# Two adaLN blocks: pooled attention, quantised FFN, selective scan, routed experts

A Trainium2 kernel in raw Bass, and a series of changes to it. Each change is traced through the code, then its result is given.

The kernel runs two transformer-like layers on 4 batches of 512 tokens held in `x_tok`: pooled attention and an FFN quantised in blocks of 16, then a two-layer selective scan and a routed expert stage. Each engine has its own instruction stream in one block, and named semaphores carry every dependency between streams. `Chain` orders dependent instructions inside one engine by marking an instruction and waiting for its count. Many buffers have two or four slots picked by `b % 2` or `n % 4`, and counted waits such as `after(dve, q["m_lo"], b - 3)` guard their reuse. In the scan stage each layer has its own semaphore set, `sems[l]`, so its counts start from zero.

## The inputs

The reference program's inputs, by name, type and shape:

~~~text
L0_attn_hidden_states: float32 [4, 512, 128]
L0_attn_Wq: float32 [128, 128]
L0_attn_bq: float32 [128]
L0_attn_Wqa: float32 [128, 16]
L0_attn_bqa: float32 [16]
L0_attn_Wk: float32 [128, 128]
L0_attn_bk: float32 [128]
L0_attn_Wka: float32 [128, 16]
L0_attn_bka: float32 [16]
L0_attn_Wt: float32 [128, 128]
L0_attn_bt: float32 [128]
L0_ffn_w_gate: float32 [352, 128]
L0_ffn_w_up: float32 [352, 128]
L0_ffn_w_down: float32 [128, 352]
L0_c: float32 [4, 128]
L0_wmod: float32 [128, 768]
L1_attn_W_in: float32 [2, 512, 128]
L1_attn_conv_w: float32 [2, 256, 4]
L1_attn_conv_b: float32 [2, 256]
L1_attn_W_x: float32 [2, 40, 256]
L1_attn_W_dt: float32 [2, 256, 8]
L1_attn_b_dt: float32 [2, 256]
L1_attn_A_log: float32 [2, 256, 16]
L1_attn_D: float32 [2, 256]
L1_attn_W_out: float32 [2, 128, 256]
L1_ffn_router_w: float32 [8, 128]
L1_ffn_w1: float32 [8, 128, 512]
L1_ffn_b1: float32 [8, 512]
L1_ffn_w2: float32 [8, 512, 128]
L1_ffn_b2: float32 [8, 128]
L1_c: float32 [4, 128]
L1_wmod: float32 [128, 768]
~~~

## The kernel

This version passes the check below. Parts that the changes do not touch are left out, as marked.

~~~python
from contextlib import ExitStack
import numpy as np
import concourse.bass as bass
from concourse import mybir
ALU = mybir.AluOpType
ACT = mybir.ActivationFunctionType
AX = mybir.AxisListType.X
F32 = mybir.dt.float32
BF16 = mybir.dt.bfloat16
U32 = mybir.dt.uint32
P = 128
B, S, D = 4, 512, 128
TB = S // P
NT = B * TB
T = B * S
H = 16
DH = D // H
SCALE = 1.0 / DH ** 0.5
LN_EPS = 1e-5
GATE_MIN = 0.25
FF = 352
QB = 16
QMAX = 6.0
ROUND = 2.0 ** 22
ROUND_LOW = 2.0 ** 22 + 1.0
TIE_DOWN = 1.0 - 2.0 ** -24
L = 2
DI = 2 * D
IC = DI // P
NS = 16
KC = 4
DR = 8
E = 8
HID = 512
HC = HID // P
CAP = max(1, int(S * 2.0 / E) + 1)
V_CT = 0
V_BQ = V_CT + 2 * B
V_BK = V_BQ + 1
V_BQA = V_BK + 1
V_BKA = V_BQA + 1
V_CW = V_BKA + 1
V_CB = V_CW + L * IC * KC
V_BDT = V_CB + L * IC
V_AL = V_BDT + L * IC
V_DV = V_AL + L * IC * NS
NV = V_DV + L * IC
def turns(engine, count):
    yield 0
    with engine.Fori(1, count) as i:
        yield i
def after(engine, semaphore, value):
    if not isinstance(value, int) or value > 0:
        engine.wait_ge(semaphore, value)
class Chain:
    def __init__(self, engine, sem):
        self.engine, self.sem, self.count = engine, sem, 0
    def mark(self, ins):
        ins.then_inc(self.sem, 1)
        self.count += 1
        return self.count
    def need(self, value):
        self.engine.wait_ge(self.sem, value)
    def link(self, ins):
        self.need(self.mark(ins))
def adaln_kernel(nc, x_in, vecs_in, bt_in, b2_in, w_mod_in, w_attn_in, w_ffn_in, w_in_in, w_x_in, w_dt_in,
                 w_out_in, w_router_in, b1_in, w1_in, w2_in, out):
    with ExitStack() as ctx:
        def sb(name, shape, dt=F32):
            return ctx.enter_context(nc.sbuf_tensor(name, shape, dt))
        def sem(name):
            return ctx.enter_context(nc.semaphore(name))
        ps = ctx.enter_context(nc.psum_tensor("ps", [P, 8, 512], F32))
        ident = sb("ident", [P, P])
        ones = sb("ones", [P, P])
        vecs = sb("vecs", [P, NV])
        eps = sb("eps", [P, 1])
        bt_row = sb("bt_row", [1, D])
        w_mod = sb("w_mod", [P, 2, 6 * D])
        w_attn = sb("w_attn", [P, 5, D])
        x_tok = sb("x_tok", [P, NT, D])
        xn = sb("xn", [P, NT, D])
        hT = sb("hT", [P, T])
        silu_c = sb("silu_c", [P, 2 * B])
        mod_cols = sb("mod_cols", [P, 6, B])
        gates = sb("gates", [P, 4, B, D])
        shift_b = sb("shift_b", [P, B, D])
# ... lines 88 to 93 left out
        tmpA = sb("tmpA", [P, 4096])
        tmpB = sb("tmpB", [P, 4096])
        gate_abs = tmpA[:, 0:4 * B * D].rearrange("p (g b d) -> p g b d", g=4, b=B)
        gate_sign = tmpA[:, 4 * B * D:8 * B * D].rearrange("p (g b d) -> p g b d", g=4, b=B)
        mqT, mkT = tmpA[:, 0:T], tmpA[:, T:2 * T]
        soft = tmpB[:, 0:T].rearrange("p (b s) -> p b s", b=B)
        weighted = tmpB[:, T:T + 512]
        wk_pooled = tmpB[:, T + 512:T + 1024].rearrange("p (b d) -> p b d", b=B)
        wt_pooled = tmpB[:, T + 1024:T + 1536].rearrange("p (b d) -> p b d", b=B)
        bt_gate = sb("bt_gate", [1, B, D])
        sc4 = sb("sc4", [P, 16, B])
        NQW = 6 * D + FF
        w_ffn = sb("w_ffn", [P, NQW])
        q_mag = sb("q_mag", [P, NQW])
        q_amax = sb("q_amax", [P, NQW // QB])
        q_scale = sb("q_scale", [P, 3, NQW // QB])
        q_inv = sb("q_inv", [P, 3, NQW // QB])
        big = sb("big", [P, 2 * IC * T])
        wgT = big[:, 0:2 * FF].rearrange("p (i f) -> p i f", i=2)
# ... lines 113 to 121 left out
        KD = [P, P, FF - 2 * P]
        def x_flat(b):
            return x4[:, b % 2, :, :].rearrange("p t d -> p (t d)")
        def hid_flat(pair):
            return hid[:, pair % 2, :, :].rearrange("p t f -> p (t f)")
# ... lines 127 to 135 left out
        SP = S + KC - 1
        XD, DTP = [4, 5], 6
# ... lines 138 to 154 left out
        DT_AT = [4, 8, 12]
        LAG = 3
        YS, BB, CB, OUT = [0, 2], [4, 5], 6, 7
        BE = B * E
        SLOTS = CAP - 1
# ... lines 160 to 197 left out
        ACC, SLOT, GATE, XG, HH, YY, XL, HL = range(8)
# ... lines 199 to 202 left out
        mod_raw = sem("mod_raw")
        mod_abs = sem("mod_abs")
        mod_done = sem("mod_done")
        stat_ready, std_ready, xn_ready = sem("stat_ready"), sem("std_ready"), sem("xn_ready")
        norm_tr, hT_ready = sem("norm_tr"), sem("hT_ready")
        a_mq, a_mqT, a_mk, a_mkT = (sem(n) for n in ("a_mq", "a_mqT", "a_mk", "a_mkT"))
        a_score, a_bias, a_exp_s, a_pooled = (sem(n) for n in ("a_score", "a_bias", "a_exp_s", "a_pooled"))
        a_out, a_x = sem("a_out"), sem("a_x")
        ld_ffn = sem("ld_ffn")
        nmr_ready = sem("nmr_ready")
        q_x, q_h = ({n: sem(f"{n}_{of}") for n in ("q_scale", "q_divided", "q_mag", "q_rounded", "q_done")}
                    for of in ("x", "h"))
        f_wtr, f_wT, f_wd, f_xn, f_h = (sem(n) for n in ("f_wtr", "f_wT", "f_wd", "f_xn", "f_h"))
        f_tr, f_xqT, f_gu, f_silu, f_hid = (sem(n) for n in ("f_tr", "f_xqT", "f_gu", "f_silu", "f_hid"))
        f_htr, f_hqT, f_down, f_x = (sem(n) for n in ("f_htr", "f_hqT", "f_down", "f_x"))
        ld_mamba = sem("ld_mamba")
        a_exp, a_ready = sem("a_exp"), sem("a_ready")
        LN = ["m_in", "m_u0", "m_z", "m_conv", "m_u", "m_xd", "m_dtl", "m_hi", "m_r1", "m_mid", "m_lo", "m_dtp",
              "m_abs", "m_pos", "m_ln", "m_dt", "m_dtu", "c_bb", "c_cb", "c_da", "c_cs", "c_bm", "c_scan", "c_hc", "c_sum", "c_y",
# ... lines 222 to 238 left out
        def vec(col, n=1):
            return vecs[:, col:col + n]
        @block.sync
        def _(sp):
            sp.dma_start(vecs[:], vecs_in).then_inc(ld_vec, 16)
            sp.dma_start(w_mod[:], w_mod_in).then_inc(ld_mod, 16)
            sp.dma_start(x_tok[:], x_in).then_inc(ld_x, 16)
            sp.dma_start(w_attn[:], w_attn_in).then_inc(ld_attn, 16)
            sp.dma_start(bt_row[:], bt_in).then_inc(ld_bt, 16)
            sp.dma_start(w_ffn[:], w_ffn_in).then_inc(ld_ffn, 16)
            for dst, src in ((w_in, w_in_in), (w_x, w_x_in), (w_dt, w_dt_in), (w_out, w_out_in)):
# ... lines 250 to 258 left out
            for b in range(B):
                sp.wait_ge(e_x, b + 1)
                sp.dma_start(out[:, b * TB:(b + 1) * TB, :], x_tok[:, b * TB:(b + 1) * TB, :]).then_inc(stored, 16)
            sp.wait_ge(stored, 16 * B)
        @block.gpsimd
        def _(pool):
            chain = Chain(pool, pool_chain)
            nc.gpsimd.memset(ones[:], 1.0).then_inc(consts, 1)
            nc.gpsimd.memset(eps[:], LN_EPS).then_inc(consts, 1)
            pool.wait_ge(consts, 2)
            nc.gpsimd.affine_select(out=ident[:], in_=ones[:], compare_op=ALU.is_equal, fill=0.0, base=0,
                                    pattern=[[-1, P]], channel_multiplier=1).then_inc(consts, 1)
            nc.gpsimd.iota(slot_no[:], pattern=[[1, P]], base=1, channel_multiplier=0, allow_small_or_imprecise_dtypes=True)
            nc.gpsimd.iota(slot_of[:], pattern=[[0, 1]], base=1, channel_multiplier=1, allow_small_or_imprecise_dtypes=True)
            nc.gpsimd.memset(row_sel[:], 0.0).then_inc(consts, 1)
            for part in range(3):
                pool.wait_ge(consts, 4 + part)
                nc.gpsimd.affine_select(out=row_sel[:], in_=row_sel[:], compare_op=ALU.not_equal, fill=1.0,
                                        base=-2 * NS * part, pattern=[[-1, 2 * NS], [0, P]],
                                        channel_multiplier=1).then_inc(consts, 1)
            def blocks(ap):
                return ap.rearrange("p (n q) -> p n q", q=QB)
            def divide(q, k, buf, slot):
                n = buf.shape[1] // QB
                pool.wait_ge(q["q_scale"], k + 1)
                nc.gpsimd.tensor_tensor(blocks(buf), blocks(buf), q_inv[:, slot, 0:n].unsqueeze(2).to_broadcast([P, n, QB]),
                                        ALU.mult).then_inc(q["q_divided"], 1)
            def rescale(q, k, buf, mag, slot):
                n = buf.shape[1] // QB
                pool.wait_ge(q["q_rounded"], k + 1)
                nc.gpsimd.tensor_tensor(blocks(buf), blocks(mag), q_scale[:, slot, 0:n].unsqueeze(2).to_broadcast([P, n, QB]),
                                        ALU.mult).then_inc(q["q_done"], 1)
            def modulate_x(b):
                pool.wait_ge(f_xn, b + 1)
                chain.link(nc.gpsimd.tensor_tensor(x4[:, b % 2, :, :], x4[:, b % 2, :, :],
                                                   scale_b[:, b, :].unsqueeze(1).to_broadcast([P, TB, D]), ALU.mult))
                nc.gpsimd.tensor_tensor(x4[:, b % 2, :, :], x4[:, b % 2, :, :],
                                        shift_b[:, b, :].unsqueeze(1).to_broadcast([P, TB, D]), ALU.add).then_inc(f_h, 1)
            divide(q_x, 0, w_ffn[:], 0)
            rescale(q_x, 0, w_ffn[:], q_mag[:], 0)
            modulate_x(0)
            divide(q_x, 1, x_flat(0), 0)
            rescale(q_x, 1, x_flat(0), mag_x, 0)
            pool.wait_ge(f_wT, 3)
            for b in range(B):
                for k, n in enumerate(KD):
                    ins = nc.gpsimd.tensor_tensor(wd_gated[0:n, b, k, :], wdT[0:n, k, :], gates[0:n, 1, b, :], ALU.mult)
                ins.then_inc(f_wd, 1)
            modulate_x(1)
            for pair in range(2 * B + 1):
                b = pair // 2
                if pair % 2 == 0 and b + 1 < B:
                    divide(q_x, b + 2, x_flat(b + 1), 0)
                if pair < 2 * B:
                    divide(q_h, pair, hid_flat(pair), 1 + pair % 2)
                if pair:
                    rescale(q_h, pair - 1, hid_flat(pair - 1), mag_h[:, (pair - 1) % 2, :], 1 + (pair - 1) % 2)
                if pair % 2 == 0 and b + 1 < B:
                    rescale(q_x, b + 2, x_flat(b + 1), mag_x, 0)
                if pair % 2 and b + 2 < B:
                    modulate_x(b + 2)
            for l in range(L):
                q = sems[l]
                def dt_times_u(b):
                    pool.wait_ge(q["m_dt"], b + 1)
                    nc.gpsimd.tensor_tensor(dtuT[:, b, :, :], dtT[:, b, :, :], uT[:, b, :, :], ALU.mult).then_inc(q["m_dtu"], 1)
                dt_times_u(0)
                for b in turns(pool, B):
                    for n in range(NS):
                        at = NS * b + n
                        pool.wait_ge(q["c_scan"], at + 1)
                        pool.wait_ge(q["c_cs"], at + 1)
                        after(pool, q["c_sum"], at - 3)
                        nc.gpsimd.tensor_tensor(hc[:, n % 4, :, :], hs[:, n % 2, :, :],
                                                c_row[:, n % 4, :].unsqueeze(1).to_broadcast([P, IC, S]),
                                                ALU.mult).then_inc(q["c_hc"], 1)
                        if isinstance(b, int) and n in DT_AT:
                            dt_times_u(1 + DT_AT.index(n))
            pool.wait_ge(m_x, B)
            nc.gpsimd.iota(token_no, pattern=[[1, S]], base=0, channel_multiplier=0,
                           allow_small_or_imprecise_dtypes=True).then_inc(consts, 1)
            chain.link(nc.gpsimd.affine_select(out=own_batch[:], in_=ones[0:BE, 0:B], compare_op=ALU.is_ge, fill=0.0,
                                               base=0, pattern=[[-E, B]], channel_multiplier=1))
# ... lines 342 to 344 left out
        def _(act):
            act.wait_ge(ld_vec, 16)
            nc.scalar.activation(silu_c[:], vec(V_CT, 2 * B), ACT.Silu).then_inc(c_ready, 1)
            act.wait_ge(mod_raw, 3)
            nc.scalar.activation(gate_abs, gates[:], ACT.Abs, scale=2.0).then_inc(mod_abs, 1)
            act.wait_ge(stat_ready, NT)
            act.wait_ge(consts, 3)
            nc.scalar.activation(std[:], mv[:, :, 1], ACT.Sqrt, bias=eps[:, 0:1]).then_inc(std_ready, 1)
            def magnitudes(q, k, buf, mag):
                act.wait_ge(q["q_divided"], k + 1)
                nc.scalar.activation(mag, buf, ACT.Abs, scale=ROUND).then_inc(q["q_mag"], 1)
            for b in range(B):
                act.wait_ge(norm_tr, b + 1)
                act.wait_ge(mod_done, 1)
                nc.scalar.activation(hT[:, b * S:(b + 1) * S], ps[:, b, :], ACT.Identity, bias=mod_cols[:, 0, b:b + 1],
                                     scale=mod_cols[:, 1, b:b + 1]).then_inc(hT_ready, 1)
# ... lines 361 to 373 left out
            act.wait_ge(f_wtr, 1)
            nc.scalar.copy(wgT, ps[:, 0:2, 0:FF]).then_inc(f_wT, 1)
            nc.scalar.copy(wdT[:, 0:2, :], ps[:, 2, 0:2 * P].rearrange("p (k d) -> p k d", k=2)).then_inc(f_wT, 1)
            nc.scalar.copy(wdT[0:KD[2], 2, :], ps[0:KD[2], 2, 2 * P:3 * P]).then_inc(f_wT, 1)
            act.wait_ge(stat_ready, 2 * NT)
# ... lines 379 to 388 left out
            def evacuate_x(b):
                act.wait_ge(f_tr, b + 1)
                after(act, f_gu, 2 * (b - 1))
                nc.scalar.copy(xqT[:, b % 2, :], ps[:, 0, :]).then_inc(f_xqT, 1)
            def evacuate_hidden(pair):
                act.wait_ge(f_htr, pair + 1)
                after(act, f_down, pair - 1)
                src = ps[:, 5:7, 0:3 * P].rearrange("p t (k n) -> p t k n", k=3)
                nc.scalar.copy(hqT[:, pair % 2, :, 0:2, :], src[:, :, 0:2, :])
                nc.scalar.copy(hqT[0:KD[2], pair % 2, :, 2, :], src[0:KD[2], :, 2, :]).then_inc(f_hqT, 1)
            normalise_x(0)
            normalise_x(1)
# ... lines 401 to 419 left out
            evacuate_hidden(2 * B - 1)
            act.wait_ge(stat_ready, 3 * NT)
            nc.scalar.activation(std[:], mv[:, :, 1], ACT.Sqrt, bias=eps[:, 0:1]).then_inc(std_ready, 1)
            for b in range(B):
# ... lines 424 to 426 left out
            for l in range(L):
# ... lines 428 to 431 left out
                for b in range(B + 2):
                    if b >= 2:
                        k = b % 2
                        act.wait_ge(q["m_xd"], b - 1)
                        after(act, q["m_dtp"], b - 2)
                        nc.scalar.copy(dt_low, ps[2 * NS:2 * NS + DR, XD[k], :]).then_inc(q["m_dtl"], 1)
                        nc.scalar.copy(bc_parts[0:2 * NS, b - 2, :], ps[0:2 * NS, XD[k], :]).then_inc(q["m_hi"], 1)
                    if b < B:
                        act.wait_ge(q["m_in"], 2 * b + 1)
                        act.wait_ge(pad_ready, l + 1)
                        after(act, q["m_conv"], IC * (b - 1))
                        nc.scalar.copy(u_pad[:, b % 2, :, KC - 1:SP], ps[:, 0:2, :]).then_inc(q["m_u0"], 1)
                        after(act, q["m_u"], IC * (b - 1))
                        for i in range(IC):
                            ins = nc.scalar.activation(conv[:, b % 2, i, :], ps[:, i, :], ACT.Identity,
                                                       scale=vec(V_CW + (l * IC + i) * KC + KC - 1))
                        ins.then_inc(q["m_u0"], 1)
                    if b >= 2:
                        act.wait_ge(q["m_r1"], b - 1)
                        after(act, q["m_lo"], b - 3)
                        nc.scalar.copy(bc_mid[:, k, :], bc_rest[:, k, :]).then_inc(q["m_mid"], 1)
                        nc.scalar.copy(bc_parts[2 * NS:4 * NS, b - 2, :], bc_rest[:, k, :]).then_inc(q["m_mid"], 1)
                    if 0 < b <= B:
                        for i in range(IC):
                            act.wait_ge(q["m_conv"], IC * (b - 1) + i + 1)
                            nc.scalar.activation(uT[:, b - 1, i, :], conv[:, (b - 1) % 2, i, :], ACT.Silu,
                                                 bias=vec(V_CB + l * IC + i)).then_inc(q["m_u"], 1)
                    if b < B:
                        act.wait_ge(q["m_in"], 2 * b + 2)
                        nc.scalar.activation(zT[:, b, :, :], ps[:, 2:4, :], ACT.Silu).then_inc(q["m_z"], 1)
                    if b >= 2:
# ... lines 463 to 471 left out
                def softplus_log(b):
                    act.wait_ge(q["m_abs"], b + 1)
                    nc.scalar.activation(splus[:, b, :, :], splus[:, b, :, :], ACT.Exp, scale=-1.0).then_inc(q["m_ln"], 1)
                    act.wait_ge(q["m_ln"], 2 * b + 1)
                    nc.scalar.activation(splus[:, b, :, :], splus[:, b, :, :], ACT.Ln, bias=1.0).then_inc(q["m_ln"], 1)
# ... lines 477 to 479 left out
                for b in turns(act, B):
                    for n in range(NS):
# ... lines 482 to 486 left out
                        after(act, q["c_hc"], at - 3)
                        nc.scalar.copy(c_row[:, n % 4, :], ps[:, CB, :]).then_inc(q["c_cs"], 1)
                        for i in range(IC):
                            ins = nc.scalar.activation(da[:, n % 2, i, 1:S], dtT[:, b, i, 1:S], ACT.Exp,
                                                       scale=a_neg[:, l, i, n:n + 1])
                        ins.then_inc(q["c_da"], 1)
                        if isinstance(b, int) and n + 2 in DT_AT:
                            softplus_log(1 + DT_AT.index(n + 2))
            act.wait_ge(stat_ready, 4 * NT)
            nc.scalar.activation(std[:], mv[:, :, 1], ACT.Sqrt, bias=eps[:, 0:1]).then_inc(std_ready, 1)
            for b in range(B):
# ... lines 498 to 515 left out
            def expert_gelu(at, e):
                act.wait_ge(e_h, at + 1)
                after(act, e_y, at)
                for c in range(HC):
                    ins = nc.scalar.activation(gelu[:, c, :], ps[:, HH, c * P:(c + 1) * P], ACT.Gelu,
                                               bias=b1[:, e * HC + c:e * HC + c + 1])
                ins.then_inc(e_g, 1)
            def slot_outputs(at, e):
                act.wait_ge(e_y, at + 1)
                after(act, e_scatter, at - 1)
                nc.scalar.copy(y_slots[:, e % 2, :], ps[:, YY, 0:D]).then_inc(e_ye, 1)
# ... lines 527 to 548 left out
        def _(pe):
            def modulation():
                pe.wait_ge(c_ready, 1)
                pe.wait_ge(ld_mod, 16)
                for b in range(B):
                    nc.tensor.matmul(ps[:, b, :], silu_c[:, b:b + 1].to_broadcast([P, P]), w_mod[:, 0, 2 * D:6 * D],
                                     start=True, stop=True).then_inc(mod_mm, 1)
                for i, (layer, j) in enumerate([(0, 0), (0, 1), (1, 0), (1, 1), (1, 3), (1, 4)]):
                    mm = nc.tensor.matmul(ps[:, 4, i * B:(i + 1) * B], w_mod[:, layer, j * D:(j + 1) * D],
# ... lines 558 to 565 left out
            def project(bank, sem_, lhsT, rhs):
                nc.tensor.matmul(ps[:, bank, :], lhsT, rhs, start=True, stop=True).then_inc(sem_, 1)
            modulation()
            pe.wait_ge(consts, 3)
            for b in range(B):
                pe.wait_ge(xn_ready, TB * (b + 1))
                pe.wait_ge(mod_done, 1)
                for j in range(TB):
                    mm = nc.tensor.transpose(ps[:, b, j * P:(j + 1) * P], xn[:, b * TB + j, :], ident[:])
# ... lines 575 to 583 left out
                project(4 + b, a_score, w_attn[:, 1, :], mqT[:, b * S:(b + 1) * S])
            for b in range(B):
                pe.wait_ge(a_pooled, b + 1)
                pe.wait_ge(a_mkT, b + 1)
                pe.wait_ge(a_exp_s, b + 1)
                project(4 + b, a_score, wk_pooled[:, b, :], mkT[:, b * S:(b + 1) * S])
            for b in range(B):
                pe.wait_ge(a_pooled, B + b + 1)
                for j in range(TB):
                    nc.tensor.matmul(ps[:, b, j * P:(j + 1) * P], mqT[:, (b * TB + j) * P:(b * TB + j + 1) * P],
                                     wt_pooled[:, b, :], start=True, stop=False)
                    mm = nc.tensor.matmul(ps[:, b, j * P:(j + 1) * P], ones[0:1, :], bt_gate[:, b, :],
                                          start=False, stop=True)
                mm.then_inc(a_out, 1)
            pe.wait_ge(q_x["q_done"], 1)
            pe.wait_ge(a_x, B)
            for i in range(2):
                for k, n in enumerate(KD):
                    nc.tensor.transpose(ps[:, i, k * P:k * P + n], w_ffn[0:n, (3 * i + k) * D:(3 * i + k + 1) * D],
                                        ident[0:n, 0:n])
            for k, n in enumerate(KD):
                mm = nc.tensor.transpose(ps[0:n, 2, k * P:(k + 1) * P], w_ffn[:, 6 * D + k * P:6 * D + k * P + n], ident[:])
            mm.then_inc(f_wtr, 1)
            def transpose_x(b):
                pe.wait_ge(q_x["q_done"], b + 2)
                after(pe, f_xqT, b)
                pe.wait_ge(f_wT, 3)
                for j in range(TB):
                    mm = nc.tensor.transpose(ps[:, 0, j * P:(j + 1) * P], x4[:, b % 2, j, :], ident[:])
                mm.then_inc(f_tr, 1)
# ... lines 614 to 697 left out
                def add_state(at, n):
                    half = n // (NS // 2)
                    pe.wait_ge(q["c_hc"], at + 1)
                    for i in range(IC):
                        mm = nc.tensor.matmul(ps[:, YS[half] + i, :], ident[:], hc[:, n % 4, i, :],
                                              start=(n % (NS // 2) == 0), stop=(n % (NS // 2) == NS // 2 - 1))
                    mm.then_inc(q["c_sum"], 1)
                def project_out():
                    for i in range(IC):
                        mm = nc.tensor.matmul(ps[:, OUT, :], w_out[:, l, i, :], y_sb[:, i, :], start=(i == 0),
                                              stop=(i == IC - 1))
                    mm.then_inc(q["c_out"], 1)
# ... lines 710 to 773 left out
            def rows(at, e):
                after(pe, e_place, at)
                nc.tensor.matmul(ps[:, SLOT, :], row_sel[0:BE, bass.ds(at, 1), :].rearrange("p r n -> p (r n)"), slot_rows,
                                 start=True, stop=True)
                nc.tensor.matmul(ps[:, GATE, :], row_sel[:, bass.ds(at, 1), :].rearrange("p r n -> p (r n)"), gate_parts,
                                 start=True, stop=True).then_inc(e_rows, 1)
            def hidden(at, e):
                pe.wait_ge(e_xg, at + 1)
                after(pe, e_g, at)
                for c in range(HC):
                    mm = nc.tensor.matmul(ps[:, HH, c * P:(c + 1) * P], w1[:, e, c * P:(c + 1) * P], xg[:, e % 2, :],
                                          start=True, stop=True)
                mm.then_inc(e_h, 1)
            def outputs(at, e):
                pe.wait_ge(e_g, at + 1)
                after(pe, e_ye, at)
                for c in range(HC):
                    mm = nc.tensor.matmul(ps[:, YY, 0:D], gelu[:, c, :], w2[:, e, c, :], start=(c == 0), stop=(c == HC - 1))
                mm.then_inc(e_y, 1)
# ... lines 793 to 808 left out
            def last_hidden(experts):
                pe.wait_ge(last_act, 1)
                for e in experts:
                    for c in range(HC):
                        mm = nc.tensor.matmul(ps[:, HL, (e * HC + c) * B:(e * HC + c + 1) * B], w1[:, e, c * P:(c + 1) * P],
                                              xl[:, :, e], start=True, stop=True)
                mm.then_inc(last_pe, 1)
            def last_outputs(experts):
                pe.wait_ge(last_act, 2)
                for e in experts:
                    for c in range(HC):
                        mm = nc.tensor.matmul(ps[:, XL, e * B:(e + 1) * B], w2[:, e, c, :], hl[:, e * HC + c, :],
                                              start=(c == 0), stop=(c == HC - 1))
                mm.then_inc(last_pe, 1)
# ... lines 823 to 858 left out
        def _(dve):
            v = nc.vector
            chain = Chain(dve, dve_chain)
            def layer_norm_stats():
                for t in range(NT):
                    m = chain.mark(v.bn_stats(stats[:, t, :], x_tok[:, t, :]))
                for t in range(NT):
                    chain.need(m - NT + 1 + t)
                    v.bn_aggr(mv[:, t, :], stats[:, t, :]).then_inc(stat_ready, 1)
            def normalise(turn):
                dve.wait_ge(std_ready, turn)
                chain.link(v.reciprocal(rstd[:], std[:]))
                for t in range(NT):
                    v.tensor_scalar(xn[:, t, :], x_tok[:, t, :], mv[:, t, 0:1], rstd[:, t:t + 1], ALU.subtract,
                                    ALU.mult).then_inc(xn_ready, 1)
            def scales(q, buf, slot):
                n = buf.shape[1] // QB
                chain.link(v.tensor_reduce(q_amax[:, 0:n], buf.rearrange("p (n q) -> p n q", q=QB), AX, ALU.max,
                                           apply_absolute_value=True))
                chain.link(v.tensor_scalar(q_scale[:, slot, 0:n], q_amax[:, 0:n], 1.0 / QMAX, 1e-12, ALU.mult, ALU.max))
                chain.link(v.reciprocal(q_inv[:, slot, 0:n], q_scale[:, slot, 0:n]))
                v.tensor_scalar(q_inv[:, slot, 0:n], q_inv[:, slot, 0:n], TIE_DOWN, None, ALU.mult).then_inc(q["q_scale"], 1)
            def round_fp4(q, k, buf, mag):
                dve.wait_ge(q["q_divided"], k + 1)
                dve.wait_ge(q["q_mag"], k + 1)
                chain.link(v.scalar_tensor_tensor(buf, mag, ROUND_LOW, buf, ALU.max, ALU.add))
                v.scalar_tensor_tensor(mag, mag, ROUND_LOW, buf, ALU.max, ALU.subtract).then_inc(q["q_rounded"], 1)
            v.memset(da[:, :, :, 0:1], 0.0).then_inc(decay_zero, 1)
            dve.wait_ge(ld_x, 16)
# ... lines 888 to 890 left out
            v.tensor_scalar(scale_b[:], ps[:, 0:B, 2 * D:3 * D], 1.0, None, ALU.add)
            v.tensor_copy(gates[:, 0, :, :], ps[:, 0:B, 0:D]).then_inc(mod_raw, 1)
            v.tensor_copy(gates[:, 1, :, :], ps[:, 0:B, 3 * D:4 * D]).then_inc(mod_raw, 1)
            chain.link(v.tensor_copy(mod_cols[:], ps[:, 4, 0:6 * B].rearrange("p (i b) -> p i b", i=6)))
            for i in (1, 3, 5):
                chain.link(v.tensor_scalar(mod_cols[:, i, :], mod_cols[:, i, :], 1.0, None, ALU.add))
            dve.wait_ge(mod_mm, B + 6 + 2)
            v.tensor_copy(gates[:, 2:4, :, :].rearrange("p g b d -> p g (b d)"), ps[:, 5:7, :]).then_inc(mod_raw, 1)
            dve.wait_ge(mod_raw, 3)
            chain.link(v.tensor_scalar(gate_sign, gates[:], 0.0, 0.5, ALU.is_ge, ALU.subtract))
            dve.wait_ge(mod_abs, 1)
            chain.link(v.scalar_tensor_tensor(gates[:].rearrange("p g b d -> p (g b d)"),
                                              gate_abs.rearrange("p g b d -> p (g b d)"), 2 * GATE_MIN,
                                              gate_sign.rearrange("p g b d -> p (g b d)"), ALU.max, ALU.mult))
            dve.wait_ge(ld_vec, 16)
            chain.link(v.tensor_scalar(sc4[:, 0, 0:2], vec(V_BQA, 2), SCALE, None, ALU.mult))
            dve.wait_ge(ld_bt, 16)
            chain.link(v.tensor_tensor(bt_gate[:], bt_row[:].unsqueeze(1).to_broadcast([1, B, D]), gates[0:1, 0, :, :],
                                       ALU.mult))
            v.memset(sc4[:, 1, :], 0.0).then_inc(mod_done, 1)
            normalise(1)
            dve.wait_ge(ld_ffn, 16)
            scales(q_x, w_ffn[:], 0)
            for b in range(B):
                dve.wait_ge(a_mk, b + 1)
                v.tensor_scalar(mkT[:, b * S:(b + 1) * S], ps[:, b, :], vec(V_BK), None, ALU.add).then_inc(a_mkT, 1)
            def pool_heads(k, src, at):
                for b in range(B):
# ... lines 919 to 923 left out
                v.tensor_scalar(sc4[:, at + 1, :], sc4[:, at, :], -1.0, sc4[:, 0, k:k + 1],
                                ALU.mult, ALU.add).then_inc(a_bias, 1)
                for b in range(B):
                    dve.wait_ge(a_exp_s, k * B + b + 1)
# ... lines 928 to 936 left out
                                ALU.mult).then_inc(a_pooled, 1)
            pool_heads(1, mkT, 8)
            chain.link(v.tensor_tensor(sc4[:, 14, :], sc4[:, 13, :], sc4[:, 6, :], ALU.mult))
            for b in range(B):
                chain.link(v.scalar_tensor_tensor(wt_pooled[:, b, :], w_attn[:, 4, :], sc4[:, 14, b:b + 1], ident[:],
                                                  ALU.mult, ALU.add))
                v.tensor_tensor(wt_pooled[:, b, :], wt_pooled[:, b, :], gates[:, 0, b, :], ALU.mult).then_inc(a_pooled, 1)
            for b in range(B):
                dve.wait_ge(a_out, b + 1)
                xb = x_tok[:, b * TB:(b + 1) * TB, :].rearrange("p t d -> p (t d)")
                v.tensor_tensor(xb, xb, ps[:, b, :], ALU.add).then_inc(a_x, 1)
            dve.wait_ge(a_x, B)
            layer_norm_stats()
            dve.wait_ge(std_ready, 2)
            chain.link(v.reciprocal(rstd[:], std[:]))
            v.scalar_tensor_tensor(nmr[:], mv[:, :, 0], -1.0, rstd[:], ALU.mult, ALU.mult).then_inc(nmr_ready, 1)
            def scales_x(b):
                dve.wait_ge(f_h, b + 1)
                dve.wait_ge(q_x["q_done"], b + 1)
                scales(q_x, x_flat(b), 0)
            def add_down(pair):
                dve.wait_ge(f_down, pair + 1)
                xh = x_tok[:, 2 * pair:2 * pair + 2, :]
                v.tensor_tensor(xh, xh, ps[:, 7, 0:2 * P].rearrange("p (t d) -> p t d", t=2), ALU.add).then_inc(f_x, 1)
            scales_x(0)
            round_fp4(q_x, 1, x_flat(0), mag_x)
# ... lines 963 to 986 left out
            for l in range(L):
                q = sems[l]
                if l:
                    dve.wait_ge(sems[0]["c_scan"], B * NS)
                    dve.wait_ge(sems[0]["c_y"], B)
                v.memset(u_pad[:, :, :, 0:KC - 1], 0.0).then_inc(pad_ready, 1)
                for b in range(B + 2):
                    if b >= 2:
                        k = b % 2
                        dve.wait_ge(q["m_hi"], b - 1)
                        after(dve, q["m_mid"], 2 * (b - 3))
                        after(dve, q["m_lo"], b - 3)
                        v.tensor_tensor(bc_rest[:, k, :], ps[0:2 * NS, XD[k], :], bc_parts[0:2 * NS, b - 2, :],
                                        ALU.subtract).then_inc(q["m_r1"], 1)
                    if b < B:
                        dve.wait_ge(q["m_u0"], 2 * b + 2)
                        marks = [0] * IC
                        for tap in range(KC - 1):
                            for i in range(IC):
                                if tap:
# ... lines 1007 to 1011 left out
                                    marks[i] = chain.mark(ins)
                                else:
                                    ins.then_inc(q["m_conv"], 1)
                    if b >= 2:
                        dve.wait_ge(q["m_dtp"], b - 1)
                        for i in range(IC):
                            ins = v.tensor_scalar(dtT[:, b - 2, i, :], ps[:, DTP + i, :], vec(V_BDT + l * IC + i), 0.0,
                                                  ALU.add, ALU.max)
                        ins.then_inc(q["m_pos"], 1)
                        dve.wait_ge(q["m_mid"], 2 * (b - 1))
                        v.tensor_tensor(bc_parts[4 * NS:6 * NS, b - 2, :], bc_rest[:, k, :], bc_mid[:, k, :],
                                        ALU.subtract).then_inc(q["m_lo"], 1)
                if l == 0:
                    dve.wait_ge(a_exp, 1)
                    v.tensor_scalar(a_neg[:], a_neg[:], -1.0, None, ALU.mult).then_inc(a_ready, 1)
                def softplus(b):
                    dve.wait_ge(q["m_ln"], 2 * b + 2)
                    dve.wait_ge(q["m_pos"], b + 1)
                    v.tensor_tensor(dtT[:, b, :, :], dtT[:, b, :, :], splus[:, b, :, :], ALU.add).then_inc(q["m_dt"], 1)
                softplus(0)
                def first_half(b):
                    dve.wait_ge(q["c_sum"], NS * b + NS // 2)
                    after(dve, q["c_out"], b)
                    for i in range(IC):
                        ins = v.scalar_tensor_tensor(y_sb[:, i, :], uT[:, b, i, :], vec(V_DV + l * IC + i),
                                                     ps[:, YS[0] + i, :], ALU.mult, ALU.add)
                    ins.then_inc(y_part, 1)
                def add_halves(b):
                    dve.wait_ge(q["c_sum"], NS * b)
                    dve.wait_ge(y_part, 2 * B * l + 2 * b - 1)
                    v.tensor_tensor(y_sb[:], y_sb[:], ps[:, YS[1]:YS[1] + IC, :], ALU.add).then_inc(y_part, 1)
                def gate_y(b):
                    dve.wait_ge(y_part, 2 * B * l + 2 * b)
                    v.tensor_tensor(y_sb[:], y_sb[:], zT[:, b - 1, :, :], ALU.mult).then_inc(q["c_y"], 1)
                def store_h(b):
                    dve.wait_ge(q["c_out"], b)
                    cols = slice((b - 1) * S, b * S) if isinstance(b, int) else bass.ds((b - 1) * S, S)
                    if l == 0:
                        v.tensor_copy(h1T[:, cols], ps[:, OUT, :]).then_inc(q["c_h"], 1)
                    else:
                        v.tensor_tensor(h1T[:, cols], hT[:, cols], ps[:, OUT, :], ALU.add).then_inc(q["c_h"], 1)
                for b in turns(dve, B):
                    for n in range(NS):
# ... lines 1055 to 1060 left out
                        v.tensor_tensor(dbu[:, k, :, :], dtuT[:, b, :, :],
                                        ps[:, BB[k], :].unsqueeze(1).to_broadcast([P, IC, S]), ALU.mult).then_inc(q["c_bm"], 1)
                        dve.wait_ge(q["c_bm"], at + 1)
                        dve.wait_ge(q["c_da"], at + 1)
                        after(dve, q["c_hc"], at - 1)
                        v.tensor_tensor_scan(hs[:, k, :, :].rearrange("p i s -> p (i s)"),
                                             da[:, k, :, :].rearrange("p i s -> p (i s)"),
                                             dbu[:, k, :, :].rearrange("p i s -> p (i s)"), 0.0, ALU.mult,
                                             ALU.add).then_inc(q["c_scan"], 1)
                        if isinstance(b, int) and n + 1 in DT_AT:
                            softplus(1 + DT_AT.index(n + 1))
# ... lines 1072 to 1127 left out
            def load_batch(b):
                after(dve, e_gather, E * b)
                after(dve, e_xg, E * b)
                v.tensor_copy(xn_b, xn[:, bass.ds(b * TB, TB), :])
                v.tensor_copy(mod_b[:], mod_cols[:, 4:6, bass.ds(b, 1)].rearrange("p i b -> p (i b)")).then_inc(e_batch, 1)
            def add_batch(b):
                dve.wait_ge(e_sum, b)
                v.tensor_tensor(gated_sum, ps[:, ACC, :].rearrange("p (t d) -> p t d", t=TB),
                                gates[:, 3, bass.ds(b - 1, 1), :].to_broadcast([P, TB, D]), ALU.mult).then_inc(e_drain, 1)
                dve.wait_ge(e_drain, b)
                xb = x_tok[:, bass.ds((b - 1) * TB, TB), :]
                v.tensor_tensor(xb, xb, gated_sum, ALU.add).then_inc(e_x, 1)
            def one_hot_rows(at, e):
                dve.wait_ge(e_rows, at + 1)
                dve.wait_ge(e_gate_rows, at + 1)
                after(dve, e_scatter, at - 1)
                v.scalar_tensor_tensor(place[:, e % 2, :], ps[:, SLOT, :], slot_of[:, 0:1], gate_rows, ALU.is_equal,
                                       ALU.mult).then_inc(e_place, 1)
            load_batch(0)
            dve.wait_ge(e_mid, 2)
            v.tensor_tensor(gate_parts[2 * BE:3 * BE, :], gate_rest, gate_mid, ALU.subtract).then_inc(e_lo, 1)
            v.scalar_tensor_tensor(end_w[BE:2 * BE, :], slot_be, float(CAP), end_w[0:BE, :], ALU.is_equal,
                                   ALU.mult).then_inc(e_end, 1)
            for b in turns(dve, B):
                for e in range(E):
# ... lines 1153 to 1156 left out
                    v.tensor_tensor(pick[:, e % 2, :, :], slot_tok[:, :, bass.ds(at, 1)].to_broadcast([P, TB, P]),
                                    slot_no[:].unsqueeze(1).to_broadcast([P, TB, P]), ALU.is_equal).then_inc(e_pick, 1)
                    if e or not isinstance(b, int):
                        one_hot_rows(at - 1, (e - 1) % E)
                    if e == 2 and not isinstance(b, int):
                        add_batch(b)
                    if e == 3 and isinstance(b, int):
                        dve.wait_ge(last_pe, 3)
                        v.tensor_tensor(hl, ps[:, HL, 0:BE * HC].rearrange("p (f b) -> p f b", b=B),
                                        b1[:].unsqueeze(2).to_broadcast([P, E * HC, B]), ALU.add).then_inc(l_b1, 1)
                    if e == 6 and isinstance(b, int):
                        dve.wait_ge(last_pe, 5)
                        v.tensor_copy(yl, ps[:, XL, 0:BE].rearrange("p (e b) -> p b e", e=E)).then_inc(l_yT, 1)
                    if e == 7 and isinstance(b, int):
                        dve.wait_ge(last_pe, 6)
                        dve.wait_ge(consts, 9)
                        v.tensor_tensor(end_rhs[BE:2 * BE, :, :], ps[0:BE, HL, 0:P].unsqueeze(1).to_broadcast([BE, B, D]),
                                        own_batch[:].unsqueeze(2).to_broadcast([BE, B, D]), ALU.mult).then_inc(l_end, 1)
            one_hot_rows(B * E - 1, E - 1)
            add_batch(B)
def _layout(x):
# ... lines 1178 to 1186 left out
    b2 = np.zeros((B, E, B, D), np.float32)
    for b in range(B):
        b2[b, :, b, :] = f("L1_ffn_b2")
    b2 = b2.reshape(B * E, B, D)
    pad = lambda w: np.concatenate([w, np.zeros((3 * P - FF, D), w.dtype)]).reshape(3, P, D).transpose(1, 0, 2)
    order = np.concatenate([np.arange(DR, DR + 2 * NS), np.arange(DR)])
    return {
        "x_in": f("L0_attn_hidden_states").reshape(NT, P, D).transpose(1, 0, 2),
        "vecs_in": np.concatenate(vecs, axis=1),
        "bt_in": f("L0_attn_bt").reshape(1, D),
        "b2_in": b2,
        "w_mod_in": np.stack([f("L0_wmod"), f("L1_wmod")], axis=1),
        "w_attn_in": np.stack([f("L0_attn_Wq"), heads(f("L0_attn_Wqa")), f("L0_attn_Wk"), heads(f("L0_attn_Wka")),
                               f("L0_attn_Wt")], axis=1),
        "w_ffn_in": np.concatenate([pad(f("L0_ffn_w_gate")).reshape(P, -1), pad(f("L0_ffn_w_up")).reshape(P, -1),
                                    f("L0_ffn_w_down")], axis=1),
        "w_in_in": f("L1_attn_W_in").transpose(2, 0, 1),
        "w_x_in": f("L1_attn_W_x")[:, order].reshape(L, DR + 2 * NS, IC, P).transpose(3, 0, 2, 1),
        "w_dt_in": f("L1_attn_W_dt").transpose(2, 0, 1),
# ... lines 1206 to 1211 left out
def kernel(**inputs):
# ... lines 1213 to 1216 left out
    args = {n: nc.dram_tensor(n, a.shape, mybir.dt.from_np(a.dtype), kind="ExternalInput").ap()
            for n, a in arrays.items()}
    out = nc.dram_tensor("out", (P, NT, D), F32, kind="ExternalOutput").ap()
# ... lines 1220 to 1223 left out
~~~

## The check

Each version is built for the chip and then run in the instruction-level simulator with its race detector on. The run must end, and the outputs must be finite and agree with the reference within bounds. A version can fail by a data race (a PSUM bank conflict among them), a semaphore race, a deadlock, NaN or inf, wrong values, a read of memory that it has not written, or a refusal by the build. The simulator fills memory that was never written with NaN and refuses most reads of bytes that still belong to an earlier tile.

## Change 1, to the kernel above

~~~diff
--- before.py
+++ after.py
@@ -322,6 +322,15 @@
                 def dt_times_u(b):
                     pool.wait_ge(q["m_dt"], b + 1)
                     nc.gpsimd.tensor_tensor(dtuT[:, b, :, :], dtT[:, b, :, :], uT[:, b, :, :], ALU.mult).then_inc(q["m_dtu"], 1)
+                for b in range(B):
+                    k = b % 2
+                    pool.wait_ge(q["m_r1"], b + 1)
+                    nc.gpsimd.tensor_copy(bc_mid[:, k, :], bc_rest[:, k, :]).then_inc(q["m_mid"], 1)
+                    nc.gpsimd.tensor_copy(bc_parts[2 * NS:4 * NS, b, :], bc_rest[:, k, :]).then_inc(q["m_mid"], 1)
+                    pool.wait_ge(q["m_mid"], 2 * (b + 1))
+                    nc.gpsimd.tensor_tensor(bc_parts[4 * NS:6 * NS, b, :], bc_rest[:, k, :], bc_mid[:, k, :],
+                                            ALU.subtract).then_inc(q["m_lo"], 1)
+                    pool.wait_ge(q["m_lo"], b + 1)
                 dt_times_u(0)
                 for b in turns(pool, B):
                     for n in range(NS):
@@ -446,11 +455,6 @@
                             ins = nc.scalar.activation(conv[:, b % 2, i, :], ps[:, i, :], ACT.Identity,
                                                        scale=vec(V_CW + (l * IC + i) * KC + KC - 1))
                         ins.then_inc(q["m_u0"], 1)
-                    if b >= 2:
-                        act.wait_ge(q["m_r1"], b - 1)
-                        after(act, q["m_lo"], b - 3)
-                        nc.scalar.copy(bc_mid[:, k, :], bc_rest[:, k, :]).then_inc(q["m_mid"], 1)
-                        nc.scalar.copy(bc_parts[2 * NS:4 * NS, b - 2, :], bc_rest[:, k, :]).then_inc(q["m_mid"], 1)
                     if 0 < b <= B:
                         for i in range(IC):
                             act.wait_ge(q["m_conv"], IC * (b - 1) + i + 1)
@@ -994,7 +998,6 @@
                     if b >= 2:
                         k = b % 2
                         dve.wait_ge(q["m_hi"], b - 1)
-                        after(dve, q["m_mid"], 2 * (b - 3))
                         after(dve, q["m_lo"], b - 3)
                         v.tensor_tensor(bc_rest[:, k, :], ps[0:2 * NS, XD[k], :], bc_parts[0:2 * NS, b - 2, :],
                                         ALU.subtract).then_inc(q["m_r1"], 1)
@@ -1018,9 +1021,6 @@
                             ins = v.tensor_scalar(dtT[:, b - 2, i, :], ps[:, DTP + i, :], vec(V_BDT + l * IC + i), 0.0,
                                                   ALU.add, ALU.max)
                         ins.then_inc(q["m_pos"], 1)
-                        dve.wait_ge(q["m_mid"], 2 * (b - 1))
-                        v.tensor_tensor(bc_parts[4 * NS:6 * NS, b - 2, :], bc_rest[:, k, :], bc_mid[:, k, :],
-                                        ALU.subtract).then_inc(q["m_lo"], 1)
                 if l == 0:
                     dve.wait_ge(a_exp, 1)
                     v.tensor_scalar(a_neg[:], a_neg[:], -1.0, None, ALU.mult).then_inc(a_ready, 1)
~~~

The change moves the two copies that fill `bc_mid` and `bc_parts[2 * NS:4 * NS]`, and the subtraction into `bc_parts[4 * NS:6 * NS]`, to `pool`, and drops one `m_mid` wait on `dve`. Two things are to be checked: whether `bc_rest` is rewritten only after both copies and the subtraction have read it, and whether `pool` can always reach its `m_r1` waits without a cycle among the engines.

In its turn `b`, `dve` writes `bc_rest[:, k, :]` for batch `b - 2`; that half last held batch `b - 4`. The write stands behind `after(dve, q["m_lo"], b - 3)`. `pool` adds one to `m_lo` per batch, so `b - 3` covers the subtractions of batches 0 to `b - 4`. Each subtraction follows `pool.wait_ge(q["m_mid"], 2 * (b + 1))` in `pool`'s own numbering, and only its two copies per batch add to `m_mid`. All three reads are over before the rewrite, and the dropped wait is implied.

`pool` needs `m_r1` at 1 to 4. `dve` gives the first two without an `m_lo` wait, since `after` skips -1 and 0. The third needs `m_lo` 1 and the fourth 2, from turns that needed `m_r1` 1 and 2.

In layer 1 `dve` first waits for `c_scan` 64 and `c_y` 4 of layer 0. These rest on `c_hc` products that stand ahead of `pool`'s layer-1 turns and behind its wait for `m_lo` 4. Neither wait needs `pool`'s layer-1 turns, so no cycle forms, and the old halves are free.

Verdict: it passes the check.

Result: the version passed the check.

## Change 2, on top of change 1

~~~diff
--- before.py
+++ after.py
@@ -330,7 +330,6 @@
                     pool.wait_ge(q["m_mid"], 2 * (b + 1))
                     nc.gpsimd.tensor_tensor(bc_parts[4 * NS:6 * NS, b, :], bc_rest[:, k, :], bc_mid[:, k, :],
                                             ALU.subtract).then_inc(q["m_lo"], 1)
-                    pool.wait_ge(q["m_lo"], b + 1)
                 dt_times_u(0)
                 for b in turns(pool, B):
                     for n in range(NS):
~~~

The change removes the `m_lo` wait with which `pool` closes each turn of the loop that fills `bc_mid` and `bc_parts`. Two things are to be checked: whether each half of `bc_mid` is overwritten only after the subtraction two turns earlier has read it, and whether the last subtractions of a layer finish before `bc_parts` is read and the next layer reuses `bc_rest` and `bc_mid`.

In turn `b`, `pool` copies into `bc_mid[:, k, :]` after `pool.wait_ge(q["m_r1"], b + 1)`. In `pool`'s numbering, `dve` adds that count after seeing `m_lo` at `b - 1`, which covers subtractions 0 to `b - 2`. The half was last read by subtraction `b - 2`, so this place holds.

The next layer's reuse lies behind `c_y` 4, hence behind all of `pool`'s `c_hc` products. Something comes sooner. The fourth subtraction reads `bc_rest` on partitions 0–31 and writes `bc_parts[4 * NS:6 * NS, b, :]`, partitions 64–95; its 32 lanes fall to Q7 cores 0 and 1, which own the partitions it reads. Next is `dt_times_u(0)`, which waits for `m_dt` 1 and writes 128 partitions of `dtuT`, with cores 4 and 5 on 64–95. `softplus(0)` gives that count on `dve`, whose largest `m_lo` wait is 2, at `b` = 5.

The Trainium skill's page "GPSIMD Engine Reference" says consecutive Pool instructions are no barrier between cores. Core 4 can write partitions 64–79 while core 0 still writes there. The bytes differ, but two cores write one 16-partition block unordered, a data race.

Verdict: it fails with a data race.

Result: the version failed with a data race.

~~~text
RaceCondition: Serialization hazard (Pool instruction with Q7 core 0 writing SBUF partitions 64-79 then Pool instruction with Q7 core 4 writing SBUF partitions 64-79): the earlier instruction is Pool instruction #72 and engine Pool is only synchronized with Pool instructions through #71 when the current instruction issues; two Q7 cores both reading, or both writing, the same 16 SBUF partitions at the same time can corrupt data and hang the Pool engine (seen on trn2 hardware). Make the Pool engine wait for the earlier instruction's completion before it issues the current one.
Earlier instruction:
[cut]
~~~

## Change 3, on top of change 1

~~~diff
--- before.py
+++ after.py
@@ -75,7 +75,7 @@
         ones = sb("ones", [P, P])
         vecs = sb("vecs", [P, NV])
         eps = sb("eps", [P, 1])
-        bt_row = sb("bt_row", [1, D])
+        bt_row = sb("bt_row", [P, D])
         w_mod = sb("w_mod", [P, 2, 6 * D])
         w_attn = sb("w_attn", [P, 5, D])
         x_tok = sb("x_tok", [P, NT, D])
@@ -100,7 +100,7 @@
         weighted = tmpB[:, T:T + 512]
         wk_pooled = tmpB[:, T + 512:T + 1024].rearrange("p (b d) -> p b d", b=B)
         wt_pooled = tmpB[:, T + 1024:T + 1536].rearrange("p (b d) -> p b d", b=B)
-        bt_gate = sb("bt_gate", [1, B, D])
+        bt_gate = sb("bt_gate", [P, B, D])
         sc4 = sb("sc4", [P, 16, B])
         NQW = 6 * D + FF
         w_ffn = sb("w_ffn", [P, NQW])
@@ -209,6 +209,7 @@
         a_score, a_bias, a_exp_s, a_pooled = (sem(n) for n in ("a_score", "a_bias", "a_exp_s", "a_pooled"))
         a_out, a_x = sem("a_out"), sem("a_x")
         ld_ffn = sem("ld_ffn")
+        x_biased = sem("x_biased")
         nmr_ready = sem("nmr_ready")
         q_x, q_h = ({n: sem(f"{n}_{of}") for n in ("q_scale", "q_divided", "q_mag", "q_rounded", "q_done")}
                     for of in ("x", "h"))
@@ -294,6 +295,15 @@
                                                    scale_b[:, b, :].unsqueeze(1).to_broadcast([P, TB, D]), ALU.mult))
                 nc.gpsimd.tensor_tensor(x4[:, b % 2, :, :], x4[:, b % 2, :, :],
                                         shift_b[:, b, :].unsqueeze(1).to_broadcast([P, TB, D]), ALU.add).then_inc(f_h, 1)
+            pool.wait_ge(mod_done, 1)
+            pool.wait_ge(ld_bt, 16)
+            chain.link(nc.gpsimd.tensor_tensor(bt_gate[:], bt_row[:].unsqueeze(1).to_broadcast([P, B, D]),
+                                               gates[:, 0, :, :], ALU.mult))
+            pool.wait_ge(xn_ready, NT)
+            for b in range(B):
+                xb = x_tok[:, b * TB:(b + 1) * TB, :]
+                nc.gpsimd.tensor_tensor(xb, xb, bt_gate[:, b, :].unsqueeze(1).to_broadcast([P, TB, D]),
+                                        ALU.add).then_inc(x_biased, 1)
             divide(q_x, 0, w_ffn[:], 0)
             rescale(q_x, 0, w_ffn[:], q_mag[:], 0)
             modulate_x(0)
@@ -594,10 +604,8 @@
             for b in range(B):
                 pe.wait_ge(a_pooled, B + b + 1)
                 for j in range(TB):
-                    nc.tensor.matmul(ps[:, b, j * P:(j + 1) * P], mqT[:, (b * TB + j) * P:(b * TB + j + 1) * P],
-                                     wt_pooled[:, b, :], start=True, stop=False)
-                    mm = nc.tensor.matmul(ps[:, b, j * P:(j + 1) * P], ones[0:1, :], bt_gate[:, b, :],
-                                          start=False, stop=True)
+                    mm = nc.tensor.matmul(ps[:, b, j * P:(j + 1) * P], mqT[:, (b * TB + j) * P:(b * TB + j + 1) * P],
+                                     wt_pooled[:, b, :], start=True, stop=True)
                 mm.then_inc(a_out, 1)
             pe.wait_ge(q_x["q_done"], 1)
             pe.wait_ge(a_x, B)
@@ -908,9 +916,6 @@
                                               gate_sign.rearrange("p g b d -> p (g b d)"), ALU.max, ALU.mult))
             dve.wait_ge(ld_vec, 16)
             chain.link(v.tensor_scalar(sc4[:, 0, 0:2], vec(V_BQA, 2), SCALE, None, ALU.mult))
-            dve.wait_ge(ld_bt, 16)
-            chain.link(v.tensor_tensor(bt_gate[:], bt_row[:].unsqueeze(1).to_broadcast([1, B, D]), gates[0:1, 0, :, :],
-                                       ALU.mult))
             v.memset(sc4[:, 1, :], 0.0).then_inc(mod_done, 1)
             normalise(1)
             dve.wait_ge(ld_ffn, 16)
@@ -947,6 +952,7 @@
                 v.tensor_tensor(wt_pooled[:, b, :], wt_pooled[:, b, :], gates[:, 0, b, :], ALU.mult).then_inc(a_pooled, 1)
             for b in range(B):
                 dve.wait_ge(a_out, b + 1)
+                dve.wait_ge(x_biased, b + 1)
                 xb = x_tok[:, b * TB:(b + 1) * TB, :].rearrange("p t d -> p (t d)")
                 v.tensor_tensor(xb, xb, ps[:, b, :], ALU.add).then_inc(a_x, 1)
             dve.wait_ge(a_x, B)
@@ -1193,7 +1199,7 @@
     return {
         "x_in": f("L0_attn_hidden_states").reshape(NT, P, D).transpose(1, 0, 2),
         "vecs_in": np.concatenate(vecs, axis=1),
-        "bt_in": f("L0_attn_bt").reshape(1, D),
+        "bt_in": np.broadcast_to(f("L0_attn_bt"), (P, D)),
         "b2_in": b2,
         "w_mod_in": np.stack([f("L0_wmod"), f("L1_wmod")], axis=1),
         "w_attn_in": np.stack([f("L0_attn_Wq"), heads(f("L0_attn_Wqa")), f("L0_attn_Wk"), heads(f("L0_attn_Wka")),
~~~

The change widens `bt_row` and `bt_gate` to all partitions and has `pool` add the gated bias to `x_tok`, replacing the `ones`-by-`bt_gate` matmul. Two things are to be checked: whether every read of the unbiased `x_tok` ends before `pool` writes it, and whether `x_biased` orders each of `pool`'s additions before `dve` adds `ps` to the same batch.

The unbiased `x_tok` is read by `v.bn_stats` and by the 16 `v.tensor_scalar` instructions of `normalise(1)`. Each of the 16 adds one to `xn_ready`, and `pool`'s additions stand behind `pool.wait_ge(xn_ready, NT)` with `NT` = 16. `normalise(1)` itself waits for `std_ready`, whose `ACT.Sqrt` waits for `stat_ready` 16, and each `v.bn_aggr` waits for its `v.bn_stats`. Every such read ends first. `bt_gate` is ready as well: `gates` is closed by a `chain.link` ahead of the memset that raises `mod_done`, and `pool` links its own product before adding.

`pool` issues four additions, one `x_biased` increment each. The Trainium skill's page "GPSIMD Engine Reference" has an instruction complete only when all eight cores are done, and each core finishes its share before starting the next. A count of `b + 1` therefore means the first `b + 1` additions. `dve.wait_ge(x_biased, b + 1)` precedes the add of `ps[:, b, :]` into the same batch. `pool`'s waits need loads and `dve` work up to `normalise(1)`, whose own waits ask nothing later of `pool`, so no circle forms, and the sum keeps all three terms.

Verdict: it passes the check.

Result: the version passed the check.

## Change 4, to the kernel above

~~~diff
--- before.py
+++ after.py
@@ -994,7 +994,6 @@
                     if b >= 2:
                         k = b % 2
                         dve.wait_ge(q["m_hi"], b - 1)
-                        after(dve, q["m_mid"], 2 * (b - 3))
                         after(dve, q["m_lo"], b - 3)
                         v.tensor_tensor(bc_rest[:, k, :], ps[0:2 * NS, XD[k], :], bc_parts[0:2 * NS, b - 2, :],
                                         ALU.subtract).then_inc(q["m_r1"], 1)
~~~

The change removes the `m_mid` wait that `dve` makes before it writes `bc_rest[:, k, :]`. Two things are to be checked: whether both scalar copies of the batch that last used that half of `bc_rest` have finished before `dve` rewrites it, and whether the subtraction into `bc_parts[4 * NS:6 * NS]` that reads the same half has also finished by then.

In turn `b`, `dve` writes the half `k = b % 2` of `bc_rest` for batch `b - 2`; batch `b - 4` used it last, in turn `b - 2`. In that turn `dve` itself executed `dve.wait_ge(q["m_mid"], 2 * (b - 1))`, which with `b - 2` put in asks for `2 * (b - 3)`. That is the very count of the removed line: 2 for `b` = 4, 4 for `b` = 5. The scalar engine adds two per batch, and its copies for a later batch need an `m_r1` that `dve` has not yet given at that wait. The count therefore stands for both copies of batch `b - 4`. For `b` = 2 and 3 the removed line waited for nothing, as `after` skips -2 and 0.

The subtraction for batch `b - 4` adds the increment that brings `m_lo` to `b - 3`. `after(dve, q["m_lo"], b - 3)` still precedes the write and asks for 1 and 2 at `b` = 4 and 5. All three readers of the half are complete when `v.tensor_tensor(bc_rest[:, k, :]` issues.

Verdict: it passes the check.

Result: the version passed the check.

## Change 5, on top of change 3

~~~diff
--- before.py
+++ after.py
@@ -309,12 +309,12 @@
             modulate_x(0)
             divide(q_x, 1, x_flat(0), 0)
             rescale(q_x, 1, x_flat(0), mag_x, 0)
+            modulate_x(1)
             pool.wait_ge(f_wT, 3)
             for b in range(B):
                 for k, n in enumerate(KD):
                     ins = nc.gpsimd.tensor_tensor(wd_gated[0:n, b, k, :], wdT[0:n, k, :], gates[0:n, 1, b, :], ALU.mult)
                 ins.then_inc(f_wd, 1)
-            modulate_x(1)
             for pair in range(2 * B + 1):
                 b = pair // 2
                 if pair % 2 == 0 and b + 1 < B:
@@ -952,7 +952,6 @@
                 v.tensor_tensor(wt_pooled[:, b, :], wt_pooled[:, b, :], gates[:, 0, b, :], ALU.mult).then_inc(a_pooled, 1)
             for b in range(B):
                 dve.wait_ge(a_out, b + 1)
-                dve.wait_ge(x_biased, b + 1)
                 xb = x_tok[:, b * TB:(b + 1) * TB, :].rearrange("p t d -> p (t d)")
                 v.tensor_tensor(xb, xb, ps[:, b, :], ALU.add).then_inc(a_x, 1)
             dve.wait_ge(a_x, B)
@@ -1004,6 +1003,7 @@
                     if b >= 2:
                         k = b % 2
                         dve.wait_ge(q["m_hi"], b - 1)
+                        after(dve, q["m_mid"], 2 * (b - 3))
                         after(dve, q["m_lo"], b - 3)
                         v.tensor_tensor(bc_rest[:, k, :], ps[0:2 * NS, XD[k], :], bc_parts[0:2 * NS, b - 2, :],
                                         ALU.subtract).then_inc(q["m_r1"], 1)
~~~

The change moves `modulate_x(1)` ahead of `pool`'s `f_wT` wait, removes `dve`'s `x_biased` wait, and restores an `m_mid` wait before `bc_rest` is written. Two things are to be checked: whether `f_xn` can reach 2 without needing anything `pool` issues after `modulate_x(1)`, and whether each of `pool`'s additions to `x_tok` finishes before `dve` reads and writes that batch.

`modulate_x(1)` waits for `f_xn` 2 and now passes only the `f_wT` wait and the `wd_gated` products; the pair loop already followed it. On the scalar engine `normalise_x(0)` and `normalise_x(1)` come after the copies that bring `f_wT` to 3, behind `f_wtr` 1 and `stat_ready` 32. `pool`'s last part in these is `rescale(q_x, 0, w_ffn[:], q_mag[:], 0)`, earlier in its queue. Half 1 of `x4` has no earlier batch to wait for. `f_xn` reaches 2.

`pool`'s four additions precede `divide(q_x, 0, w_ffn[:], 0)`, and all span 128 partitions. By the Trainium skill's page "GPSIMD Engine Reference" each core finishes its share before starting the next, so `q_divided` 1 means the additions are complete. `round_fp4` waits for that count. `scales_x(0)` needs `q_done` 1, hence `q_rounded` 1, which only `round_fp4` adds. From `pool_heads(1, mkT, 8)` to `scales_x(0)` no such call stands, so the first call lies ahead of `dve`'s adds.

The restored wait asks for `m_mid` 2 and 4, counts already implied by `m_lo` 1 and 2.

Verdict: it passes the check.

Result: the version passed the check.
